# A change to a kernel

A Trainium2 kernel in raw Bass. Each change is traced through the code before it is run; then its result is given, and at the end why.

## The inputs

From the reference program:

~~~python
kernel_name = 'mk_lm_tower_d1_tok_ids256_r4_b7be50'
~~~

The reference program's inputs, by name, type and shape:

~~~text
x: int32 [2, 2048]
L0_tok_ple_table: float32 [32000, 512]
L0_attn_ln_g: float32 [64]
L0_attn_ln_b: float32 [64]
L0_attn_in_w: float32 [256, 64]
L0_attn_conv_w: float32 [128, 4]
L0_attn_conv_b: float32 [128]
L0_attn_out_w: float32 [64, 256]
L0_attn_f_in_w: float32 [256, 128]
L0_attn_f_conv_w: float32 [128, 4]
L0_attn_f_conv_b: float32 [128]
L0_attn_f_xproj_w: float32 [40, 128]
L0_attn_f_dt_w: float32 [128, 8]
L0_attn_f_dt_b: float32 [128]
L0_attn_f_Alog: float32 [128, 16]
L0_attn_f_D: float32 [128]
L0_attn_f_out_w: float32 [128, 128]
L0_attn_b_in_w: float32 [256, 128]
L0_attn_b_conv_w: float32 [128, 4]
L0_attn_b_conv_b: float32 [128]
L0_attn_b_xproj_w: float32 [40, 128]
L0_attn_b_dt_w: float32 [128, 8]
L0_attn_b_dt_b: float32 [128]
L0_attn_b_Alog: float32 [128, 16]
L0_attn_b_D: float32 [128]
L0_attn_b_out_w: float32 [128, 128]
L0_ffn_router_w: float32 [32, 64]
L0_ffn_router_b: float32 [32]
L0_ffn_W1: float32 [32, 64, 16]
L0_ffn_b1: float32 [32, 16]
L0_ffn_W2: float32 [32, 16, 64]
L0_ffn_b2: float32 [32, 64]
~~~

## The kernel

This version passes the check below. Parts that the changes do not touch are left out, as marked.

~~~python
from contextlib import ExitStack
import numpy as np
import concourse.bass as bass
from concourse import mybir
from concourse.alu_op_type import AluOpType as ALU
ACT = mybir.ActivationFunctionType
F32 = mybir.dt.float32
BF16 = mybir.dt.bfloat16
I32 = mybir.dt.int32
AX = mybir.AxisListType.X
P = 128
T = 512
NQ = 4
NR = 4
BIG = float(2.0 ** 120)
EPS = 1e-5
class Chain:
    def __init__(self, eng, sem):
        self.eng, self.sem, self.k = eng, sem, 0
    def mark(self, ins):
        ins.then_inc(self.sem, 1)
        self.k += 1
    def wait(self):
        self.eng.wait_ge(self.sem, self.k)
    def step(self, ins):
        self.mark(ins)
        self.wait()
def build(nc, ins, out):
# ... lines 29 to 31 left out
    DM = ins["L0_attn_ln_g"].shape[0]
# ... lines 33 to 35 left out
    E, _, H = ins["L0_ffn_W1"].shape
# ... lines 37 to 43 left out
    NBLK = E * H // P
# ... lines 45 to 75 left out
    dve_nth, pool_nth = {}, {}
# ... lines 77 to 92 left out
    with ExitStack() as ctx:
# ... lines 94 to 96 left out
        def sem(name):
            if name not in sems:
                sems[name] = ctx.enter_context(nc.semaphore(name))
            return sems[name]
        def wait(eng, name, value):
            if value > 0:
                eng.wait_ge(sem(name), value)
        ps = ctx.enter_context(nc.psum_tensor("ps", [P, 8, T], F32))
# ... lines 105 to 107 left out
        ident = sb("ident", [P, P])
# ... lines 109 to 115 left out
        XR = DM + E + 1
# ... lines 117 to 119 left out
        negA = sb("negA", [P, 2, NQ, NR])
        dt_b = sb("dt_b", [P, 2])
# ... lines 122 to 124 left out
        w1 = sb("w1", [XR, NBLK, P])
# ... lines 126 to 128 left out
        rank = sb("rank", [P, E])
# ... lines 130 to 133 left out
        ranki = sb("ranki", [P, E], I32)
# ... lines 135 to 139 left out
        st = sb("st", [P, NR, NQ, T])
        dtS = sb("dtS", [P, 2, NQ, T])
        duS = sb("duS", [P, 2, NQ, T])
        repB = sb("repB", [P, 2, 2, T])
        repC = sb("repC", [P, 2, NR, T])
        v_ = sb("v_", [P, T])
        e_ = sb("e_", [P, T])
        l_ = sb("l_", [P, T])
        dt = sb("dt", [P, T])
        du = sb("du", [P, T])
        bc_sb = sb("bc_sb", [2 * NS, T])
        ga = sb("ga", [P, T])
# ... lines 152 to 158 left out
        xfT = sb("xfT", [XR, 2, T])
# ... lines 160 to 165 left out
        def carve(at, *shape, rows=P):
            n = int(np.prod(shape))
            v = staging[0:rows, at:at + n]
            if len(shape) > 1:
                names = "abcd"[:len(shape)]
                v = v.rearrange(f"p ({' '.join(names)}) -> p {' '.join(names)}",
                                **{k: s for k, s in zip(names, shape)})
            return v, at + n
        in_w, a = carve(0, 2, DM)
        conv_w, a = carve(a, 3, 4)
        dir_w, a = carve(a, 2, 2, P)
        taps, a = carve(a, 2, 2, DM)
        dir_taps, a = carve(a, 2, 4, P)
        xbc, a = carve(a, 2, P, rows=2 * NS)
        xdt, a = carve(a, 2, P, rows=R)
        dt_w, a = carve(a, 2, R)
        dskip, a = carve(a, 2)
        dir_ow, a = carve(a, 2, P)
        out_w, a = carve(a, 4 * DM, rows=DM)
        router_w, a = carve(a, DM, rows=E)
        alog, a = carve(a, 2, NQ, NS)
        idx_f, a = carve(a, P, rows=TILES)
        idx_g, a = carve(a, P, rows=TILES)
# ... lines 189 to 194 stand in the diff
        def conv_wT(d, k):
            return wT[:, 2 + 4 * d + k, :]
        Y, SHORT, PRE, ZED, LONG = 3, 4, 5, 6, 7
        BANKS = {12: (PRE, LONG, PRE, LONG), 13: (PRE, LONG, PRE, LONG), 14: (PRE, 0, 1, 2), 15: (0, 1, 2, Y)}
        def out_bank(u):
            return SHORT if u == UNITS - 1 else PRE if u in BANKS else LONG
        lg_ps = ps[:, ZED, 256:256 + TC * E].rearrange("p (t e) -> p t e", e=E)
        eq_ps = ps[:, ZED, 384:384 + TC * E].rearrange("p (t e) -> p t e", e=E)
# ... lines 203 to 215 left out
        def decay_bank(u, r, q):
            return ps[:, (NQ * NR * u + NQ * r + q) % 3, :]
# ... lines 218 to 260 left out
        def _(sp):
# ... lines 262 to 271 left out
            def store_dt(u):
                sp.wait_ge(sem("dt_ready"), u + 1)
                sp.dma_start(dt_dram[u], dt[:]).then_inc(sem("dt_in_dram"), 16)
            def store_du(u):
                sp.wait_ge(sem("du_ready"), u + 1)
                sp.dma_start(du_dram[u], du[:]).then_inc(sem("du_in_dram"), 16)
            def first_half(h):
                two = slice(2 * h, 2 * h + 2)
                sp.wait_ge(sem("dt_in_dram"), 16)
                for m in range(4):
                    sp.dma_start(dtS[32 * m:32 * m + 32, 0, two],
                                 dt_dram[0].rearrange("(q d) t -> d q t", d=32)[:, two]).then_inc(sem(f"dt_first_{h}"), 16)
                sp.wait_ge(sem("du_in_dram"), 16)
                for m in range(4):
                    sp.dma_start(duS[32 * m:32 * m + 32, 0, two],
                                 du_dram[0].rearrange("(q d) t -> d q t", d=32)[:, two]).then_inc(sem(f"du_first_{h}"), 16)
            def load_dt(u):
                wait(sp, "decay_ready", NQ * NR * (u - 1))
# ... lines 290 to 293 left out
            def load_du(u):
                if u >= 2:
                    sp.wait_ge(sem("dbu_dve"), dve_nth[u - 2, NR - 1])
                if u >= 3:
                    sp.wait_ge(sem("dbu_pool"), pool_nth[u - 2, on_pool(u - 2)[-1]])
                sp.wait_ge(sem("du_in_dram"), 16 * (u + 1))
# ... lines 300 to 314 left out
            def load_C(u):
                wait(sp, "hc_ready", NR * (u - 1))
# ... lines 317 to 360 left out
        def _(pool):
# ... lines 362 to 366 left out
            pool.affine_select(out=ident[:], in_=ident[:], compare_op=ALU.not_equal, fill=1.0, base=0,
                               pattern=[[-1, P]], channel_multiplier=1).then_inc(sem("ident_ready"), 1)
# ... lines 369 to 377 left out
            def dt_times_x(u):
                pool.wait_ge(sem("dt_ready"), u + 1)
                wait(pool, "du_in_dram", 16 * u)
                pool.wait_ge(sem("x_ready"), u + 1)
                pool.tensor_tensor(du[:], dt[:], x_of(u), ALU.mult).then_inc(sem("du_ready"), 1)
            def input_product(u, r):
                pool.wait_ge(sem(f"duS_in_{u % 2}"), spread(u))
                pool.wait_ge(sem(f"repB_in_{u % 2}"), spread(u))
                wait(pool, "folded", NR * (u - 1) + r + 1)
                row = repB[:, u % 2, on_pool(u).index(r), :].unsqueeze(1).broadcast_to([P, NQ, T])
                pool.tensor_tensor(st[:, r], duS[:, u % 2], row, ALU.mult).then_inc(sem("dbu_pool"), 1)
            def by_c(u, r):
                if r == 0:
                    pool.wait_ge(sem(f"repC_in_{u % 2}"), 64 * (u // 2 + 1))
                pool.wait_ge(sem("scanned"), scan_nth(u, r, NQ - 1))
# ... lines 393 to 395 left out
                pool.tensor_tensor(st[:, r], st[:, r], row, ALU.mult).then_inc(sem("hc_ready"), 1)
# ... lines 397 to 399 left out
            ch.step(pool.memset(maskf, 0.0))
            fill_where(maskf.rearrange("p n (e h) -> p n e h", h=H),
                       [[-(P // H), NBLK], [-1, P // H], [0, H]], 0, -BIG)
            pool.iota(ranki[:], pattern=[[-1, E]], base=E, channel_multiplier=0).then_inc(sem("consts"), 1)
# ... lines 404 to 411 left out
            pool.wait_ge(sem("x_ready"), 1)
            for t in range(TB, TB + 4):
                gather(t)
            for u in range(UNITS):
                if u:
                    by_c(u - 1, NR - 1)
# ... lines 418 to 426 stand in the diff
                by_c(u, 0)
                by_c(u, 1)
                if u + 1 < UNITS:
                    input_product(u + 1, 0)
# ... lines 431 to 437 left out
            for q in range(NQ - 1):
                pool.wait_ge(sem("scanned"), scan_nth(u, NR - 1, q))
                pool.tensor_tensor(st[:, NR - 1, q], st[:, NR - 1, q], repC[:, u % 2, NR - 1, :], ALU.mult) \
                    .then_inc(sem("hc_ready"), 1)
        @block.tensor
        def _(pe):
            pe.wait_ge(sem("ident_ready"), 1)
            pe.wait_ge(sem("ids_clamped"), 1)
            pe.transpose(ps[:, 7, 0:TILES], idx_f, ident[0:TILES, 0:TILES]).then_inc(sem("idx_ps"), 1)
# ... lines 447 to 461 left out
            def way_b_weights():
# ... lines 463 to 470 left out
                pe.wait_ge(sem("wT_copied"), 7)
                turn(2, 0, xbc[:, 1])
                turn(2, P, dt_w[:, 1]).then_inc(sem("wT_ps"), 1)
            def dt_weights(d, copies):
                pe.wait_ge(sem("wT_copied"), copies)
                pe.matmul(ps[:, 2 if d else PRE, 2 * P:3 * P], xdt[:, d], dt_wT[:, d], start=True, stop=True) \
                  .then_inc(sem("dtproj_ps"), 1)
            def turn_chunk(n):
                pe.wait_ge(sem("u2_ready"), n + 1)
                wait(pe, "uT_ready", 2 * n)
                if n >= CB:
                    pe.wait_ge(sem("gate_ready"), n if n > CB else CB - 1)
                if n == 3:
                    pe.wait_ge(sem("bc_in_sbuf"), 2)
                for t in range(TC):
                    mm = pe.transpose(ps[:, LONG, t * P:t * P + P], flat(u2d[:, t]), ident[:])
                mm.then_inc(sem("turned"), 1)
            def x_chunk(n, bank):
                pe.wait_ge(sem("uT_ready"), 2 * n + 2)
                wait(pe, "act_ready", n if n >= CB else min(n, 2))
# ... lines 491 to 497 stand in the diff
                    pe.wait_ge(sem("u_added"), CB)
                c = n % CB
                for s in range(2):
                    mm = pe.matmul(ps[:, bank, :], wT[:, s, :], uT[:, c * T + 3 - 2 * s:c * T + 3 - 2 * s + T],
                                   start=(s == 0), stop=(s == 1))
# ... lines 503 to 509 stand in the diff
                    pe.wait_ge(sem("act_ready"), CB + 1 if n == CB - 1 else n + 1)
                    pe.wait_ge(sem("gate_ready"), n)
                c = n % CB
                pe.matmul(ps[:, bank, :], gate_wT[:], uT[0:DM, c * T + 3:c * T + 3 + T],
                          start=True, stop=True).then_inc(sem("gate_ps"), 1)
            def conv(u, bank):
# ... lines 516 to 523 stand in the diff
                    mm = pe.matmul(ps[:, bank, :], conv_wT(way(u), k), act_at(u, 6 - k if way(u) else k),
                                   start=(k == 0), stop=(k == 3))
                mm.then_inc(sem("conv_ps"), 1)
            def zed(u, bank, at):
                wait(pe, "z_ready", u)
                if u == 0:
                    pe.wait_ge(sem("act_ready"), 4)
                    pe.wait_ge(sem("wT_late"), 1)
# ... lines 532 to 538 left out
            def pre(u):
                pe.wait_ge(sem("x_ready"), u + 1)
                wait(pe, "dt_ready", u)
                pe.wait_ge(sem("dtproj_ready"), min(u, 1) + 1)
                pe.matmul(ps[:, PRE, :], dtproj[:, way(u), :], x_of(u), start=True, stop=True) \
                  .then_inc(sem("pre_ps"), 1)
            def sum_dt(u):
                pe.wait_ge(sem("sp_c"), u + 1)
                pe.matmul(ps[:, PRE, :], ident[:], l_[:], start=True, stop=False)
                pe.matmul(ps[:, PRE, :], minus[:], e_[:], start=False, stop=False)
                pe.matmul(ps[:, PRE, :], ident[:], v_[:], start=False, stop=True).then_inc(sem("dt_ps"), 1)
            def bc(u):
                pe.wait_ge(sem("x_ready"), u + 1)
                if u >= 2:
                    pe.wait_ge(sem("dbu_dve"), dve_nth[u - 2, 1 if u > 2 else NR - 1])
                elif u:
                    pe.wait_ge(sem("uT_ready"), 6)
                else:
                    pe.wait_ge(sem("wT_late"), 1)
                pe.matmul(ps[0:2 * NS, LONG if u == 1 else SHORT, :], wT[:, 15, 2 * NS * way(u):2 * NS * way(u) + 2 * NS], x_of(u),
                          start=True, stop=True).then_inc(sem("bc_ps"), 1)
            def b_rows(u, r):
                if r == 0:
# ... lines 562 to 568 stand in the diff
                        pe.wait_ge(sem("bc_in_sbuf"), 3)
                elif r == 2:
                    if u:
                        pe.wait_ge(sem("gated"), u)
                    else:
                        pe.wait_ge(sem("dbu_dve"), dve_nth[u, 1])
                elif u:
                    pe.wait_ge(sem("x0_added"), u)
                else:
                    pe.wait_ge(sem("dbu_dve"), dve_nth[u, 2])
                pe.matmul(ps[:, SHORT, :], Bw[:, way(u), r, :], x_of(u), start=True, stop=True) \
                  .then_inc(sem("b_ps"), 1)
            def skip_product(u):
# ... lines 582 to 588 stand in the diff
                    pe.matmul(ps[:, Y, :], nought[:], flat(Bw[:, 0]),
                              start=start, stop=False, skip_group_check=True)
            def write_nought(n, bank):
                for _ in range(n):
                    pe.matmul(ps[:, bank, :], nought[:], nought[:].unsqueeze(1).broadcast_to([P, TC, P]),
                              start=True, stop=True)
            def sum_states(u, r):
                pe.wait_ge(sem("hc_ready"), NR * u + r + 1)
                for q in range(NQ):
                    mm = pe.matmul(ps[32 * q:32 * q + 32, Y, :], fold[:], st[:, r, q],
                                   start=False, stop=(r == NR - 1), skip_group_check=True)
                mm.then_inc(sem("folded"), 1)
            def way_out(u):
# ... lines 602 to 604 left out
                elif u + 1 < UNITS:
                    pe.wait_ge(sem("dbu_dve"), dve_nth[u + 1, 1])
                else:
                    pe.wait_ge(sem("dbu_dve"), dve_nth[u, NR - 1])
                pe.matmul(ps[:, SHORT, :], wT[:, 12 + way(u), :], z_of(u), start=True, stop=True) \
                  .then_inc(sem("way_out"), 1)
            def partial(u):
                pe.wait_ge(sem("gated"), u + 1)
                if is_unit(u + 1) and 2 in on_dve(u + 1):
                    pe.wait_ge(sem("dbu_dve"), dve_nth[u + 1, 2])
# ... lines 615 to 637 left out
            def turn_choice(u):
# ... lines 639 to 643 left out
                else:
                    pe.wait_ge(sem("gate_ready"), NCH)
# ... lines 646 to 648 left out
            def free_bank(u, k):
                m = nth(u)
                if u < UNITS - 2:
                    if k == 0 and u == QUICK[0]:
                        pe.wait_ge(sem("dt_ready"), UNITS)
# ... lines 654 to 662 left out
                elif u < UNITS - 1:
                    if k == 0:
                        pe.wait_ge(sem("fin_ready"), m)
                    else:
                        pe.wait_ge(sem("scanned"), scan_nth(UNITS - 1, NR - 1, NQ - 1))
# ... lines 668 to 671 left out
            def hidden(u, k):
# ... lines 673 to 681 left out
                pe.matmul(ps[:, bank, :], w1[:, k, :], xfT_of(u), start=True, stop=True) \
                  .then_inc(sem("hidden_ps"), 1)
            def experts_out(u):
# ... lines 685 to 688 left out
                for k in range(NBLK + 1):
# ... lines 690 to 693 left out
                    for h in range(2):
                        half = slice(h * T // 2, (h + 1) * T // 2)
                        w, src = (w2[:, k, :], hid[:, k, half]) if k < NBLK else (b2[:], ohT[:, half])
                        mm = pe.matmul(ps[DM * h:DM * h + DM, bank, 0:T // 2], w, src, start=(k == 0),
                                       stop=(k == NBLK), skip_group_check=True)
                mm.then_inc(sem("moe_ps"), 1)
            def turn_back(u):
                pe.wait_ge(sem("moe_relu"), nth(u) + 1)
                for g in range(TC // 2):
# ... lines 703 to 708 stand in the diff
            turn_chunk(0)
            dt_weights(1, 9)
            write_nought(1, 0)
            x_chunk(0, 1)
            write_nought(1, 0)
            conv(0, 1)
# ... lines 715 to 738 stand in the diff
            pre(2)
            sum_states(0, 1)
            bc(2)
            b_rows(1, 1)
            sum_dt(2)
            for u in range(1, UNITS):
# ... lines 745 to 749 left out
                if 1 < u < UNITS:
                    b_rows(u, 1)
                if is_unit(u - 1):
                    add_nought(1)
# ... lines 754 to 826 left out
            for q in range(NQ):
                if q == 2:
                    logits(before)
                if q < NQ - 1:
                    pe.wait_ge(sem("hc_ready"), NR * UNITS + q)
# ... lines 832 to 854 left out
        def _(sc):
# ... lines 856 to 865 left out
            def decay_rates(d):
                sc.wait_ge(sem(f"way_in_{d}"), WAY[d])
                for m in range(4):
                    rows = slice(32 * m, 32 * m + 32)
                    sc.activation(negA[rows, d], alog[rows, d].rearrange("p q (r m) -> p q r m", m=4)[:, :, :, m],
                                  ACT.Exp).then_inc(sem("expA"), 1)
            def out_of_psum(dst, src, name="wT_copied"):
                sc.activation(dst, src, ACT.Copy).then_inc(sem(name), 1)
# ... lines 874 to 876 left out
            def rsqrt(n):
                w = 2 * TC if n < NCH else TC
                sc.wait_ge(sem("ln_var"), n + 1)
                sc.activation(lnr(n, 0, w), stat(n, 8, w), ACT.Ln).then_inc(sem("ln_log"), 1)
                sc.wait_ge(sem("ln_log"), n + 1)
                sc.activation(lnr(n, 1, w), lnr(n, 0, w), ACT.Exp, scale=-0.5).then_inc(sem("ln_rsqrt"), 1)
            def uT_chunk(n):
                sc.wait_ge(sem("turned"), n + 1)
                if n >= CB:
                    sc.wait_ge(sem("gate_ps"), n - CB + 1)
                at = (n % CB) * T
                for h in range(2):
                    rows = slice(DM * h, DM * h + DM)
                    sc.activation(uT[rows, at + 3 + h:at + 3 + h + T], ps[rows, LONG, :], ACT.Identity,
                                  scale=ln_g[rows, 0:1], bias=ln_b[rows, 0:1]).then_inc(sem("uT_ready"), 1)
            def act_silu(n, bank):
                sc.wait_ge(sem("x_ps"), n + 1)
                at = 3 + (n % CB) * T
                sc.activation(act[:, n // CB, at:at + T], ps[:, bank, :], ACT.Silu, bias=conv_b[:, 0:1]) \
                  .then_inc(sem("act_ready"), 1)
            def gate_silu(n, bank):
                sc.wait_ge(sem("gate_ps"), n + 1)
                sc.activation(gate[:, n * T:n * T + T], ps[:, bank, :], ACT.Silu).then_inc(sem("gate_ready"), 1)
            def conv_silu(u, bank):
                if u >= 4:
                    sc.wait_ge(sem("folded"), NR * (u - 4) + 1)
                    sc.wait_ge(sem("dbu_dve"), dve_nth[u - 4, NR - 1])
                sc.wait_ge(sem("conv_ps"), u + 1)
                sc.activation(x_of(u), ps[:, bank, :], ACT.Silu, bias=conv_b[:, 1 + way(u):2 + way(u)]) \
                  .then_inc(sem("x_ready"), 1)
# ... lines 907 to 911 left out
            def softplus_in(u):
                d = way(u)
                sc.wait_ge(sem("pre_ps"), u + 1)
                wait(sc, "dt_ready", u)
                sc.activation(v_[:], ps[:, PRE, :], ACT.Relu, bias=dt_b[:, d:d + 1]).then_inc(sem("sp_a"), 1)
                sc.activation(e_[:], ps[:, PRE, :], ACT.Abs, bias=dt_b[:, d:d + 1]).then_inc(sem("sp_a"), 1)
            def softplus_exp(u):
                sc.wait_ge(sem("sp_a"), 2 * u + 2)
                sc.activation(e_[:], e_[:], ACT.Exp, scale=-1.0).then_inc(sem("sp_e"), 1)
            def softplus_plus1(u):
                sc.wait_ge(sem("sp_e"), u + 1)
                sc.activation(ps[:, PRE, :], e_[:], ACT.Identity, bias=1.0).then_inc(sem("sp_w"), 1)
            def softplus_ln(u):
                sc.wait_ge(sem("sp_w"), u + 1)
                sc.activation(l_[:], ps[:, PRE, :], ACT.Ln).then_inc(sem("sp_l"), 1)
            def dt_out(u):
                sc.wait_ge(sem("dt_ps"), u)
                wait(sc, "dt_in_dram", 16 * u)
                sc.wait_ge(sem("du_ready"), u)
                sc.activation(dt[:], ps[:, PRE, :], ACT.Copy).then_inc(sem("dt_ready"), 1)
            def bc_out(u):
                sc.wait_ge(sem("bc_ps"), u + 1)
# ... lines 934 to 942 stand in the diff
                              scale=negA[:, way(u), q, r:r + 1]).then_inc(sem("decay_ready"), 1)
            def keep_last(u, r):
                if carries(u):
                    sc.wait_ge(sem("scanned"), scan_nth(u, r, NQ - 1))
                    sc.activation(carry[:, r, :], st[:, r, :, 0 if way(u) else T - 1], ACT.Copy) \
                      .then_inc(sem("carried"), 1)
            def new_x(u):
                sc.wait_ge(sem("attn_ps"), u + 1)
                sc.activation(x0_of(tile0(u)), ps[:, SHORT, 0:TC * DM].rearrange("p (t d) -> p t d", d=DM), ACT.Copy) \
                  .then_inc(sem("x0_added"), 1)
            def normed_out(u):
                sc.wait_ge(sem("xfT_ps"), nth(u) + 1)
                for h in range(2):
                    sc.activation(
                        xfT_of(u)[0:DM, :].rearrange("p (g h t) -> p g h t", h=2, t=P)[:, :, h],
                        ps[DM * h:DM * h + DM, ZED, 0:T // 2].rearrange("p (g t) -> p g t", t=P),
                        ACT.Copy).then_inc(sem("xfT_ready"), 1)
            def choice_mask(u):
                sc.wait_ge(sem("choice_ps"), nth(u) + 1)
                sc.activation(xfT_of(u)[DM:DM + E, :], ps[0:E, LONG, :], ACT.Identity, scale=-1.0, bias=1.0) \
                  .then_inc(sem("choiceT"), 1)
            def choice_rows(u):
                wait(sc, "moe_ps", nth(u))
                sc.activation(ohT[:], ps[0:E, LONG, :], ACT.Copy).then_inc(sem("choiceT"), 1)
# ... lines 967 to 969 left out
            def hidden_relu(u, k):
# ... lines 971 to 973 left out
                sc.activation(hid[:, k, :], ps[:, BANKS[u][k] if u in BANKS else LONG, :], ACT.Relu,
                              bias=b1[:, k:k + 1]).then_inc(sem("hidden"), 1)
# ... lines 976 to 1088 left out
            out_of_psum(dtproj[:, 0, :], ps[:, PRE, 2 * P:3 * P], "dtproj_ready")
# ... lines 1090 to 1093 left out
            uT_chunk(0)
            silu_tables()
            act_silu(0, 1)
            sc.wait_ge(sem("dtproj_ps"), 2)
            out_of_psum(dtproj[:, 1, :], ps[:, 2, 2 * P:3 * P], "dtproj_ready")
# ... lines 1099 to 1150 stand in the diff
                    softplus_exp(2)
                    softplus_plus1(2)
# ... lines 1153 to 1159 stand in the diff
                for p in range(NR * NQ):
                    decay(u, p // NQ, p % NQ)
                    between(u, p)
            last, before = UNITS - 1, UNITS - 2
            normed_out(before)
# ... lines 1165 to 1181 left out
        def _(dve):
# ... lines 1183 to 1185 left out
            ch.step(dve.tensor_scalar(idx_g, idx_f, 0.0, float(V), ALU.is_lt, ALU.mult))
            ch.step(dve.tensor_tensor(idx_g, idx_g, idx_f, ALU.add))
            ch.step(dve.tensor_scalar(idx_g, idx_g, 0.0, float(V - 1), ALU.max, ALU.min))
            dve.tensor_scalar(idx_f, idx_g, float(HID // DM), float(SLICE), ALU.mult, ALU.add) \
               .then_inc(sem("ids_clamped"), 1)
            dve.wait_ge(sem("idx_ps"), 1)
            dve.tensor_copy(idx[:], ps[:, 7, 0:TILES]).then_inc(sem("idx_ready"), 1)
            ch.mark(dve.memset(act[:, :, 0:3], 0.0))
            ch.mark(dve.memset(act[:, :, PADW - 3:PADW], 0.0))
            ch.wait()
# ... lines 1196 to 1201 stand in the diff
                                          conv_w[:, 0, k:k + 1], None, ALU.mult))
            ch.wait()
            dve.memset(lnrs[:], 0.0).then_inc(sem("taps_ready"), 1)
            def way_taps(d):
                dve.wait_ge(sem(f"way_in_{d}"), WAY[d])
                for k in range(4):
                    ch.mark(dve.tensor_scalar(dir_taps[:, d, k, :], dir_w[:, d, 0, :],
                                              conv_w[:, 1 + d, k:k + 1], None, ALU.mult))
                ch.wait()
                dve.tensor_scalar(skip[:, d, :], ident[:], dskip[:, d:d + 1], None, ALU.mult) \
                   .then_inc(sem("taps_ready"), 1)
            def wide(ap):
                return ap.unsqueeze(2).broadcast_to([P, TC, DM])
            def norm_sum(n, src):
                ch.wait()
                ch.mark(dve.tensor_reduce(stat(n, 0, TC), src, AX, ALU.add))
            def norm_centre(n, src):
                ch.wait()
                dve.scalar_tensor_tensor(xc[:, n % 2], wide(stat(n, 0, TC)), -1.0 / DM, src, ALU.mult, ALU.add) \
                   .then_inc(sem("centred"), 1)
            def norm_var(n):
                dve.wait_ge(sem("squared"), n + 1)
                ch.step(dve.tensor_reduce(stat(n, 4, TC), sq[:], AX, ALU.add))
                if n < NCH:
                    ch.step(dve.tensor_scalar(stat(n, 8 + TC, TC), stat(n, 4, TC), (1.0 + EPS) / DM, EPS * EPS,
                                              ALU.mult, ALU.add))
                dve.tensor_scalar(stat(n, 8, TC), stat(n, 4, TC), 1.0 / DM, EPS, ALU.mult, ALU.add) \
                   .then_inc(sem("ln_var"), 1)
            def norm_newton(n):
                w = 2 * TC if n < NCH else TC
                dve.wait_ge(sem("ln_rsqrt"), n + 1)
                dve.wait_ge(sem("ln_var"), n + 1)
                r = lnr(n, 1, w)
                ch.step(dve.tensor_tensor(stat(n, 16, w), stat(n, 8, w), r, ALU.mult))
                ch.step(dve.tensor_tensor(stat(n, 16, w), stat(n, 16, w), r, ALU.mult))
                ch.step(dve.scalar_tensor_tensor(stat(n, 24, w), stat(n, 16, w), -3.0, r, ALU.add, ALU.mult))
            def scaled(n, dst, k):
                return dve.scalar_tensor_tensor(dst, xc[:, n % 2], -0.5, wide(stat(n, 24 + TC * k, TC)),
                                                ALU.mult, ALU.mult)
            u_ps = ps[:, ZED, 0:TC * DM].rearrange("p (t d) -> p t d", d=DM)
            def start_u2(n):
                wait(dve, "turned", n)
                ch.mark(scaled(n, u2d[:, :, 0, :], 1))
                ch.wait()
                scaled(n, u2d[:, :, 1, :], 1).then_inc(sem("u2_ready"), 1)
            def start_residual(n):
                wait(dve, "u_added", n)
                ch.step(scaled(n, u_ps, 0))
                src = x0_of(TC * n)
                dve.tensor_tensor(src, u_ps, src, ALU.add).then_inc(sem("u_added"), 1)
            def log1p_error(u):
                dve.wait_ge(sem("sp_l"), u + 1)
                dve.scalar_tensor_tensor(e_[:], ps[:, PRE, :], -1.0, e_[:], ALU.add, ALU.subtract) \
                   .then_inc(sem("sp_c"), 1)
            def way_b_out():
                dve.wait_ge(sem("wT_ps"), 5)
                ch.mark(dve.tensor_copy(flat(wT[:, 6:10, :]), ps[:, 3, :]))
                ch.mark(dve.tensor_copy(flat(wT[:, 12:15, :]), ps[:, 4, 0:3 * P]))
# ... lines 1260 to 1270 stand in the diff
            def rates(d):
                dve.wait_ge(sem("expA"), 4 * d + 4)
                ch.wait()
                dve.tensor_scalar(negA[:, d].rearrange("p q r -> p (q r)"), negA[:, d].rearrange("p q r -> p (q r)"),
                                  -1.0, None, ALU.mult).then_inc(sem("rates_ready"), 1)
            def begin_norm(n):
                dve.wait_ge(sem(f"gathered_{n}"), 16 * TC)
                norm_sum(n, x0_of(TC * n))
                norm_centre(n, x0_of(TC * n))
            way_taps(0)
            way_taps(1)
            begin_norm(0)
            norm_var(0)
            norm_newton(0)
# ... lines 1285 to 1287 left out
            dve.wait_ge(sem("wT_copied"), 9)
            for d in range(2):
                ch.mark(dve.tensor_copy(Bw[:, d].rearrange("p r (m k) -> p (r m) k", k=32),
                                        wT[:, 15, 2 * NS * d:2 * NS * d + NS].unsqueeze(2)
                                        .broadcast_to([P, NS, 32])))
            ch.wait()
# ... lines 1294 to 1323 stand in the diff
                dve.tensor_tensor(st[:, r], duS[:, u % 2], row, ALU.mult).then_inc(sem("dbu_dve"), 1)
            def scan(u, r, q):
                if q == 0:
                    if u == 0 and r == 0:
                        pass
                    elif r in on_dve(u):
                        dve.wait_ge(sem("dbu_dve"), dve_nth[u, r])
# ... lines 1331 to 1334 left out
                order = slice(None, None, -1) if way(u) else slice(None)
                first = zero[:, 0:1] if starts(u) else carry[:, r, q:q + 1]
                dve.wait_ge(sem("decay_ready"), scan_nth(u, r, q))
                dve.tensor_tensor_scan(st[:, r, q, order], decay_bank(u, r, q)[:, order], st[:, r, q, order],
                                       first, ALU.mult, ALU.add).then_inc(sem("scanned"), 1)
            def y_by_z(u):
                dve.wait_ge(sem("folded"), NR * u + NR)
                dve.wait_ge(sem("z_ready"), u + 1)
                dve.tensor_tensor(z_of(u), ps[:, Y, :], z_of(u), ALU.mult).then_inc(sem("yz_ready"), 1)
            def by_gate(u):
                at = tile0(u) * P
                dve.wait_ge(sem("way_out"), u + 1)
                wait(dve, "attn_ps", u)
                dve.tensor_tensor(ga[:], ps[:, SHORT, :], gate[:, at:at + T], ALU.mult).then_inc(sem("gated"), 1)
# ... lines 1349 to 1357 left out
            def first_best():
                ch.wait()
                ch.step(dve.tensor_tensor(eq_ps, eq_ps, rank[:].unsqueeze(1).broadcast_to([P, TC, E]), ALU.mult))
                ch.mark(dve.tensor_reduce(mx[:, 1], eq_ps, AX, ALU.max))
            def choice(u):
                wait(dve, "choice_ps", nth(u))
                ch.wait()
                dve.tensor_tensor(oh[:], eq_ps, mx[:, 1].unsqueeze(2).broadcast_to([P, TC, E]), ALU.is_equal) \
                   .then_inc(sem("choice_ready"), 1)
            def finish(u):
                m = nth(u)
                dve.wait_ge(sem("moe_turned"), m + 1)
                wait(dve, "out_done", 16 * m)
# ... lines 1371 to 1375 left out
            def norm_first(n, src):
# ... lines 1377 to 1379 left out
                else:
                    dve.wait_ge(sem("x0_added"), LASTS[n - NCH] + 1)
                    wait(dve, "choice_ready", n - NCH)
# ... lines 1383 to 1389 left out
            def between(u, p):
# ... lines 1391 to 1431 left out
                if p == 10:
                    if u - 1 in QUICK:
                        norm_var(NCH + nth(u - 1))
                if p == 11:
                    if 2 <= u <= CB + 1:
                        start_residual(CB + u - 2)
                    if is_unit(u):
                        input_product(u, 3)
                    if u - 1 in QUICK:
                        norm_newton(NCH + nth(u - 1))
# ... lines 1442 to 1447 left out
                    if norm_a(u) is not None:
                        norm_centre(norm_a(u), norm_source(u))
                if p == 15:
                    if u - 2 in ENDS:
# ... lines 1452 to 1485 stand in the diff
                for p in range(NR * NQ):
                    scan(u, p // NQ, p % NQ)
                    between(u, p)
            last, before = UNITS - 1, UNITS - 2
            dve.wait_ge(sem("scanned"), scan_nth(last, NR - 1, NQ - 1))
            dve.wait_ge(sem(f"repC_in_{last % 2}"), 64 * (last // 2 + 1))
            dve.tensor_tensor(st[:, NR - 1, NQ - 1], st[:, NR - 1, NQ - 1], repC[:, last % 2, NR - 1, :], ALU.mult) \
# ... lines 1493 to 1501 left out
            norm_var(NCH + nth(last))
            norm_newton(NCH + nth(last))
# ... lines 1504 to 1528 left out
~~~

## The check

Each version is built for the chip and then run in the instruction-level simulator with its race detector on. The run must end, and the outputs must be finite and agree with the reference within bounds. A version can fail by a data race, a semaphore race, a deadlock, NaN or inf, wrong values, a read of memory that it has not written, or a refusal by the build. The simulator fills memory that was never written with NaN and refuses most reads of bytes that still belong to an earlier tile.

## Change 1, to the kernel above

~~~diff
--- before.py
+++ after.py
@@ -189,6 +189,7 @@
         dt_wT, a = carve(a, 2, P, rows=R)
         assert a <= 2 * NQ * T
         maskf, a = carve(3 * NQ * T, NBLK, P, rows=E)
+        sel, a = carve(a, NQ, P)
         assert a <= NR * NQ * T
         def flat(ap):
             return ap.rearrange("p a b -> p (a b)")
@@ -418,9 +419,10 @@
                 if u == 1:
                     dt_times_x(2)
                 if u == 0:
-                    pool.wait_ge(sem("dt_first_1"), 64)
+                    pool.wait_ge(sem("du_in_dram"), 16)
                     for t in range(TB + 4, TB + 12):
                         gather(t)
+                    pool.wait_ge(sem("du_spread"), NQ)
                     dt_times_x(1)
                 if 2 in on_pool(u):
                     input_product(u, 2)
@@ -491,7 +493,8 @@
                 if n == 0:
                     pe.wait_ge(sem("wT_copied"), 7)
                 if n == 1:
-                    pe.wait_ge(sem("x_ready"), 1)
+                    pe.wait_ge(sem("sp_l"), 1)
+                    pe.wait_ge(sem("sp_c"), 1)
                 if n == 2:
                     pe.wait_ge(sem("uT_ready"), 8)
                 if n == 3:
@@ -503,7 +506,7 @@
                 mm.then_inc(sem("x_ps"), 1)
             def gate_chunk(n, bank):
                 if n == 0:
-                    pe.wait_ge(sem("wT_copied"), 7)
+                    pe.wait_ge(sem("dt_ready"), 2)
                 elif n == 1:
                     pe.wait_ge(sem("x_ready"), 4)
                 else:
@@ -516,8 +519,8 @@
                 pe.wait_ge(sem("act_ready"), CB * batch(u) + (CB if way(u) else chunk(u) + 1))
                 if bank == PRE:
                     pe.wait_ge(sem("dt_ready"), u)
-                elif u == 1:
-                    pe.wait_ge(sem("dtproj_ready"), 2)
+                    if u == 2:
+                        pe.wait_ge(sem("gate_ready"), 1)
                 elif u == 3:
                     pe.wait_ge(sem("act_ready"), 3)
                 for k in range(4):
@@ -562,7 +565,7 @@
                     pe.wait_ge(sem("bc_in_sbuf"), 1)
                     pe.wait_ge(sem("rows_ready"), 1)
                 elif r == 1 and u == 0:
-                    pe.wait_ge(sem("dbu_dve"), dve_nth[u, 0])
+                    pe.wait_ge(sem("b_first"), 1)
                 elif r == 1:
                     pe.wait_ge(sem("dbu_dve"), dve_nth[u - 1, NR - 1])
                     if u == 1:
@@ -582,7 +585,7 @@
                 if u:
                     pe.wait_ge(sem("yz_ready"), u)
                 else:
-                    pe.wait_ge(sem("wT_late"), 1)
+                    pe.wait_ge(sem("dbu_dve"), dve_nth[u, 0])
                 pe.matmul(ps[:, Y, :], skip[:, way(u), :], x_of(u), start=True, stop=False, skip_group_check=True)
             def add_nought(n, start=False):
                 for _ in range(n):
@@ -703,6 +706,21 @@
                     mm = pe.transpose(ps[:, out_bank(u), T // 2 + g * P:T // 2 + g * P + P], moeT[:, g * P:g * P + P],
                                       ident[:])
                 mm.then_inc(sem("moe_turned"), 1)
+            def spread_dt(q):
+                pe.wait_ge(sem("dt_ready"), 1)
+                if q == 0:
+                    pe.wait_ge(sem("sel_ready"), 1)
+                    pe.wait_ge(sem("dtproj_ready"), 2)
+                if q == NQ - 1:
+                    pe.wait_ge(sem("scanned"), 1)
+                pe.matmul(ps[:, q % 3, :], sel[:, q], dt[:], start=True, stop=True).then_inc(sem("dt_spread"), 1)
+            def spread_du(q):
+                pe.wait_ge(sem("du_ready"), 1)
+                if q:
+                    pe.wait_ge(sem("dbu_first"), q)
+                else:
+                    pe.wait_ge(sem("wT_late"), 1)
+                pe.matmul(ps[:, Y, :], sel[:, q], du[:], start=True, stop=True).then_inc(sem("du_spread"), 1)
             dt_weights(0, 7)
             way_b_weights()
             write_nought(1, 0)
@@ -715,24 +733,32 @@
             pre(0)
             bc(0)
             write_nought(2, 0)
+            b_rows(0, 0)
+            spread_dt(0)
+            spread_du(0)
+            spread_dt(1)
             turn_chunk(1)
-            gate_chunk(0, 0)
-            b_rows(0, 0)
-            x_chunk(1, 1)
+            spread_dt(2)
+            spread_du(1)
+            x_chunk(1, PRE)
+            spread_du(2)
+            spread_dt(3)
             turn_chunk(2)
-            conv(1, 2)
+            spread_du(3)
+            b_rows(0, 1)
+            conv(1, PRE)
             pre(1)
             bc(1)
             skip_product(0)
-            add_nought(3)
+            add_nought(1)
             turn_chunk(3)
-            b_rows(0, 1)
+            b_rows(0, 2)
             sum_dt(1)
             x_chunk(2, LONG)
-            b_rows(0, 2)
+            gate_chunk(0, PRE)
+            b_rows(0, 3)
             x_chunk(3, ZED)
             conv(2, PRE)
-            b_rows(0, 3)
             sum_states(0, 0)
             zed(0, ZED, 0)
             conv(3, LONG)
@@ -934,9 +960,9 @@
                 wait(sc, "bc_in_dram", 16 * u)
                 sc.activation(bc_sb[:], ps[0:2 * NS, LONG if u == 1 else SHORT, :], ACT.Copy).then_inc(sem("bc_in_sbuf"), 1)
             def decay(u, r, q):
-                if u == 0 and r == 0:
+                if u == 0 and r == 1:
                     sc.wait_ge(sem(f"dt_first_{q // 2}"), 64)
-                elif r == 0 and q == 0:
+                elif u and r == 0 and q == 0:
                     sc.wait_ge(sem(f"dtS_in_{u % 2}"), spread(u))
                 wait(sc, "scanned", scan_nth(u, r, q) - 3)
                 sc.activation(decay_bank(u, r, q), dtS[:, u % 2, q], ACT.Exp,
@@ -1099,52 +1125,64 @@
             squares(1)
             conv_silu(0, 1)
             exp_ln_tables()
+            sc.wait_ge(sem("pre_ps"), 1)
+            sc.activation(e_[:], ps[:, PRE, :], ACT.Abs, bias=dt_b[:, 0:1]).then_inc(sem("abs_first"), 1)
+            sc.wait_ge(sem("abs_first"), 1)
+            sc.activation(e_[:], e_[:], ACT.Exp, scale=-1.0).then_inc(sem("sp_e"), 1)
+            sc.wait_ge(sem("sp_a"), 2)
+            softplus_plus1(0)
+            softplus_ln(0)
+            bc_out(0)
             squares(2)
             rsqrt(1)
-            softplus_in(0)
-            softplus_exp(0)
-            softplus_plus1(0)
-            softplus_ln(0)
+            sc.wait_ge(sem("b_ps"), 1)
+            sc.activation(ga[:], ps[:, SHORT, :], ACT.Copy).then_inc(sem("b_first"), 1)
+            sc.wait_ge(sem("rates_ready"), 1)
+            def first_decay(q):
+                sc.wait_ge(sem("dt_spread"), q + 1)
+                sc.activation(decay_bank(0, 0, q), ps[:, q % 3, :], ACT.Exp, scale=negA[:, 0, q, 0:1]) \
+                  .then_inc(sem("decay_ready"), 1)
+            first_decay(0)
+            first_decay(1)
+            uT_chunk(1)
             rsqrt(2)
-            bc_out(0)
+            first_decay(2)
             decay_rates(1)
-            uT_chunk(1)
+            first_decay(3)
             silu_tables()
-            gate_silu(0, 0)
-            act_silu(1, 1)
+            act_silu(1, PRE)
             uT_chunk(2)
             squares(3)
-            conv_silu(1, 2)
+            conv_silu(1, PRE)
             exp_ln_tables()
             rsqrt(3)
-            sc.wait_ge(sem("rates_ready"), 1)
             def first_unit(p):
-                if p == 1:
+                if p == 4:
                     softplus_in(1)
+                    softplus_exp(1)
+                if p == 5:
+                    softplus_plus1(1)
+                    softplus_ln(1)
+                if p == 6:
+                    keep_last(0, 0)
                     bc_out(1)
-                if p == 2:
-                    softplus_exp(1)
-                    softplus_plus1(1)
-                if p == 3:
-                    softplus_ln(1)
+                if p == 7:
                     uT_chunk(3)
-                if p == 5:
-                    keep_last(0, 0)
+                if p == 9:
                     dt_out(1)
-                if p == 6:
                     silu_tables()
                     act_silu(2, LONG)
+                    gate_silu(0, PRE)
                     act_silu(3, ZED)
                     exp_ln_tables()
-                if p == 9:
+                if p == 10:
                     keep_last(0, 1)
-                if p == 11:
+                if p == 13:
                     silu_tables()
                     conv_silu(2, PRE)
                     z_silu(0, ZED)
                     conv_silu(3, LONG)
                     exp_ln_tables()
-                if p == 13:
                     keep_last(0, 2)
                     softplus_in(2)
                 if p == 14:
@@ -1153,7 +1191,7 @@
                 if p == 15:
                     softplus_ln(2)
                     bc_out(2)
-            for p in range(NR * NQ):
+            for p in range(NQ, NR * NQ):
                 decay(0, p // NQ, p % NQ)
                 first_unit(p)
             for u in range(1, UNITS):
@@ -1196,6 +1234,10 @@
             ch.mark(dve.memset(nought[:], 0.0))
             ch.wait()
             dve.memset(uT[:, 0:4], 0.0).then_inc(sem("pads_ready"), 1)
+            dve.wait_ge(sem("ident_ready"), 1)
+            dve.tensor_copy(sel.rearrange("p q (m d) -> p q m d", d=32),
+                            ident[:].rearrange("p (q d) -> p q d", d=32).unsqueeze(2).broadcast_to([P, NQ, 4, 32])) \
+               .then_inc(sem("sel_ready"), 1)
             dve.wait_ge(sem("first_in"), FIRST)
             for k in range(4):
                 ch.mark(dve.tensor_scalar(taps[:, (3 - k) // 2, (3 - k) % 2, :], in_w[:, 0, :],
@@ -1260,11 +1302,14 @@
                 ch.wait()
                 dve.tensor_copy(wT[:, 11, :], ps[:, 4, 3 * P:4 * P]).then_inc(sem("wT_late"), 1)
             def first_softplus():
-                log1p_error(0)
+                dve.wait_ge(sem("sp_w"), 1)
+                dve.scalar_tensor_tensor(e_[:], ps[:, PRE, :], -1.0, e_[:], ALU.add, ALU.subtract) \
+                   .then_inc(sem("sp_c"), 1)
                 dve.wait_ge(sem("sp_c"), 1)
-                dve.tensor_tensor(l_[:], l_[:], e_[:], ALU.subtract).then_inc(sem("sp_log1p"), 1)
+                dve.tensor_tensor(v_[:], v_[:], e_[:], ALU.subtract).then_inc(sem("sp_log1p"), 1)
                 dve.wait_ge(sem("sp_log1p"), 1)
-                dve.tensor_tensor(dt[:], v_[:], l_[:], ALU.add).then_inc(sem("dt_ready"), 1)
+                dve.wait_ge(sem("sp_l"), 1)
+                dve.tensor_tensor(dt[:], l_[:], v_[:], ALU.add).then_inc(sem("dt_ready"), 1)
                 dve.wait_ge(sem("dt_ready"), 1)
                 dve.wait_ge(sem("x_ready"), 1)
                 dve.tensor_tensor(du[:], dt[:], x_of(0), ALU.mult).then_inc(sem("du_ready"), 1)
@@ -1294,30 +1339,29 @@
             dve.memset(zero[:], 0.0).then_inc(sem("rows_ready"), 1)
             rates(0)
             begin_norm(1)
-            norm_var(1)
-            begin_norm(2)
             ch.mark(dve.tensor_scalar(minus[:], ident[:], -1.0, None, ALU.mult))
-            ch.mark(dve.memset(xfT[DM:XR], 1.0))
             ch.mark(dve.memset(w1[XR - 1:XR], 0.0))
             ch.mark(dve.memset(router_wT[DM:DM + E, :], 0.0))
+            dve.wait_ge(sem("consts"), 1)
+            ch.mark(dve.tensor_copy(rank[:], ranki[:]))
+            ch.mark(dve.tensor_copy(w1[DM:DM + E], maskf))
+            norm_var(1)
+            ch.mark(dve.memset(xfT[DM:XR], 1.0))
+            begin_norm(2)
+            dve.wait_ge(sem("pre_ps"), 1)
+            dve.tensor_scalar(v_[:], ps[:, PRE, :], dt_b[:, 0:1], 0.0, ALU.add, ALU.max).then_inc(sem("sp_a"), 2)
+            dve.wait_ge(sem("sp_a"), 2)
+            first_softplus()
             norm_newton(1)
             start_u2(1)
             start_residual(1)
             norm_var(2)
-            first_softplus()
-            norm_newton(2)
-            start_u2(2)
-            start_residual(2)
-            begin_norm(3)
-            norm_var(3)
-            rates(1)
-            dve.wait_ge(sem("consts"), 1)
-            ch.mark(dve.tensor_copy(rank[:], ranki[:]))
-            ch.mark(dve.tensor_copy(w1[DM:DM + E], maskf))
-            ch.wait()
             def input_product(u, r):
                 if u:
                     dve.wait_ge(sem(f"duS_in_{u % 2}"), spread(u))
+                else:
+                    dve.wait_ge(sem("du_first_0"), 64)
+                    dve.wait_ge(sem("du_first_1"), 64)
                 dve.wait_ge(sem("b_ps"), dve_nth[u, r])
                 wait(dve, "folded", NR * (u - 1) + r + 1)
                 row = ps[:, SHORT, :].unsqueeze(1).broadcast_to([P, NQ, T])
@@ -1452,34 +1496,40 @@
                         finish(ENDS[u - 2])
                     if u - 2 in QUICK:
                         finish(u - 2)
-            def first_product(h):
-                two = slice(2 * h, 2 * h + 2)
-                dve.wait_ge(sem(f"du_first_{h}"), 64)
-                dve.wait_ge(sem("b_ps"), dve_nth[0, 0])
-                if h == 0:
+            def first_product(q):
+                dve.wait_ge(sem("du_spread"), q + 1)
+                if q == 0:
+                    dve.wait_ge(sem("b_first"), 1)
                     dve.wait_ge(sem("dtproj_ready"), 2)
                     dve.wait_ge(sem("wT_copied"), 9)
-                dve.tensor_tensor(st[:, 0, two], duS[:, 0, two], ps[:, SHORT, :].unsqueeze(1).broadcast_to([P, 2, T]),
-                                  ALU.mult).then_inc(sem("dbu_dve" if h else "dbu_first"), 1)
-                dve.wait_ge(sem("dbu_dve" if h else "dbu_first"), 1)
+                done = ("dbu_first", q + 1) if q < NQ - 1 else ("dbu_dve", 1)
+                dve.tensor_tensor(st[:, 0, q], ps[:, Y, :], ga[:], ALU.mult).then_inc(sem(done[0]), 1)
+                dve.wait_ge(sem(done[0]), done[1])
             def first_unit(p):
                 if p == 0:
+                    norm_newton(2)
+                    start_u2(2)
+                if p == 1:
+                    start_residual(2)
+                    begin_norm(3)
+                if p == 3:
+                    rates(1)
+                    norm_var(3)
+                    input_product(0, 1)
+                if p == 4:
                     norm_newton(3)
                     start_u2(3)
-                if p == 2:
+                if p == 5:
                     log1p_error(1)
                     start_residual(3)
-                if p == 3:
-                    input_product(0, 1)
-                if p == 5:
                     input_product(0, 2)
-                if p == 8:
+                if p == 9:
                     input_product(0, 3)
                 if p == 15:
                     log1p_error(2)
             for p in range(NR * NQ):
-                if p in (0, 2):
-                    first_product(p // 2)
+                if p < NQ:
+                    first_product(p)
                 scan(0, p // NQ, p % NQ)
                 first_unit(p)
             for u in range(1, UNITS):
~~~

### Trace

1. The hunks, in order.
- `sel` is carved behind `maskf`, inside `st[:,3]`.
- Pool: the `dt_first_1` wait becomes `du_in_dram` 16, and `du_spread` NQ is added before `dt_times_x(1)`.
- `x_chunk(1)` waits `sp_l` 1 and `sp_c` 1. `gate_chunk(0)` waits `dt_ready` 2. `conv(2)` waits `gate_ready` 1, and `conv(1)` loses `dtproj_ready`.
- `b_rows(0,1)` waits `b_first`; `skip_product(0)` waits `dbu_dve` 1.
- New `spread_dt` (banks 0-2) and `spread_du` (bank Y=3); the PE order changes.
- `decay`: the `dt_first` waits move to r=1.
- ScalarE prologue: new first softplus, a copy into `ga`, `first_decay`, and a new `first_unit` schedule.
- DVE: builds `sel`, computes `v_` with `sp_a` +2, has a new `first_softplus`, moves setup work, and runs `first_product` per q.

2. Space and life of `sel`. `maskf` starts at 3·4·512 = 6144 and takes NBLK·128; `sel` takes 512. With NBLK=4 the end is 7168 ≤ 8192. The first overwriter is `input_product(0, 3)` at p=9. DVE has by then passed `du_spread` 4 in `first_product(3)` and `decay_ready` 4, which follows `dt_spread` 4. All PE reads are finished.

3. Value of the spread. `sel[k,q,32m+d] = ident[k,32q+d]`, so the product gives row 32m+d = `dt[32q+d]`. That is the layout of `dtS[32m+d, q]` made by the DMA. `sel_ready` follows `ident_ready`, and PE waits for it at q=0. Values agree.

4. Banks of `spread_dt`. q=0,1,2 write banks 0,1,2. Bank 1 was last read by `conv_silu(0,1)`, and `pre(0)` already waited `x_ready` 1. Bank 2 held dtproj 1; `dtproj_ready` 2 covers it. q=3 reuses bank 0 after `scanned` 1. `first_decay` rewrites the same bank after `dt_spread` q+1. `decay(0,1,0)` uses bank 4%3=1 and waits `scanned` 5-3=2, the scan of bank 1. Every reuse is ordered.

5. Bank Y. `spread_du(0)` waits `wT_late`, which follows the DVE copy of bank 3 through `ch.wait()`. q=1..3 wait `dbu_first` q, incremented by the product that read the bank. `skip_product(0)` waits `dbu_dve` 1, the fourth product.

6. Could `dt` or `du` be overwritten under PE? `dt_out(1)` sits on ScalarE behind `first_decay(3)`, hence behind `dt_spread` 4, and waits `dt_in_dram` 16 and `du_ready` 1. `dt_times_x(1)` on Pool waits `du_spread` 4, with `du_in_dram` 16 inside it. Both are closed.

7. First softplus. ScalarE writes `e_` with Abs, waits `abs_first`, then Exp gives `sp_e`. DVE writes `v_` and adds 2 to `sp_a`. `softplus_plus1(0)` overwrites PRE after `sp_a` 2 and `sp_e` 1, so both reads are finished. DVE rewrites `e_` after `sp_w` 1, when plus1 has read it. The sum is l + (v - err), the old value rearranged. `softplus_in(1)` waits `dt_ready` 1 before replacing `v_`.

8. Is the +2 legal? The Trainium skill's overview says compute semaphores go by 1. The printed code has no other compute increment of 2. Whether the builder enforces it is not shown, so this stays a risk. The count itself fits: unit 1 waits for 4 after two more increments.

9. PRE is read by two engines at once. ScalarE's Abs and DVE's `tensor_scalar` both wait only `pre_ps` 1; ScalarE's Ln and DVE's error both wait only `sp_w` 1. The Trainium skill's PSUM page says even two reads of one bank and quadrant collide on the chip. No bytes are written in either pair, so a detector of conflicting accesses has nothing unordered with a write. The next writers wait for both sides: plus1 by `sp_a` and `sp_e`, and `x_chunk(1, PRE)` by `sp_l` and `sp_c`. This is a real hardware hazard, but whether the simulator counts it is not printed.

10. PRE afterwards. `act_silu(1, PRE)` gives `act_ready` 2, assuming `conv(1)` needs chunk 1 as its place implies. `conv(1, PRE)` then writes, `conv_silu` gives `x_ready` 2, `pre(1)` writes, `sum_dt(1)` waits `sp_c` 2, and `dt_out(1)` gives `dt_ready` 2. `gate_chunk(0, PRE)` waits that; `gate_silu` gives `gate_ready` 1, which `conv(2, PRE)` waits. The chain is whole.

11. SHORT. `bc_out(0)` precedes `b_rows(0,0)` by `bc_in_sbuf` 1. The only reader of that result is the copy to `ga`, which sets `b_first`. `b_rows(0,1)` waits it. `b_rows(0,2)` and `(0,3)` wait `dbu_dve` 2 and 3. `ga` is next written by `by_gate` on DVE, after DVE's own completed product waits.

12. Deadlock, prologue. DVE emits `begin_norm(2)` before `pre_ps`, so ScalarE's `squares(2)` can end. `norm_newton(1)` needs `rsqrt(1)`, which needs only `ln_var` 2. PE `turn_chunk(1)` gets `u2_ready` 2. ScalarE `uT_chunk(1)` follows `first_decay(1)`, and PE issues `spread_dt(1)` before `turn_chunk(1)`. `norm_newton(2)` at p=0 needs `rsqrt(2)`, which waits for nothing later on DVE.

13. Deadlock, p=1..3. `begin_norm(3)` at p=1 feeds `squares(3)`. `conv(1, PRE)` follows `spread_du(3)`, which needs `dbu_first` 3 from p=2. `rsqrt(3)` needs `norm_var(3)` at p=3; DVE reaches it with `decay_ready` 4 and `expA` 8. It progresses.

14. Deadlock, p=5..9. DVE at p=5 waits `b_ps` 3; PE needs `turn_chunk(3)`, so `bc_in_sbuf` 2 from ScalarE p=6. That decay waits `dt_first_1` 64 and `scanned` 4 only. `dt_out(1)` at p=9 needs `scanned` 7 before it, given after DVE p=5. PE `b_rows(0,3)` needs `dbu_dve` 3, and `x_chunk(3)` needs `u_added` 4, both from p=5. ScalarE's order LONG, PRE, ZED matches PE's. p=13 finds conv 2, zed 0 and conv 3 issued.

15. Moved reads. `input_product(0,1)` waits both `du_first` semaphores. `decay(0,1,q)` waits `dt_first_0` and `dt_first_1`. Staging: `alog` reads end by `expA` 8 before `st[:,1]` is written. `maskf` is copied after `consts` 1, which Pool sets before its `x_ready` wait. `dt_b`'s load sits in left-out lines; DVE waited `way_in_0` and `way_in_1` in `way_taps`.

16. No unordered write, starved wait or wrong value was found. The riskiest new access is DVE's read of PRE beside ScalarE's; later writers are closed by `sp_a` 2 and by `sp_l` plus `sp_c`. The double read and the increment of 2 leave some chance of B or H. The forecast is a pass.

Verdict before the run: it passes the check (chance of passing: 70 in 100).

### Result

The version failed with a data race.

~~~text
PsumBankConflict: PSUM bank conflict (core 0): DVE READ(ps) and the earlier Activation READ(ps) both use PSUM bank 5, partitions 0-31, and nothing orders them: the earlier instruction is Activation instruction #41 and engine DVE is only synchronized with Activation instructions through #40.
Prior Instruction I-2597 : ACT Activation wait:S[pre_ps]>=1 out=[dt.float32@e__set:[[512, 128], [1, 512]]] in=[dt.float32@ps_set+2560:[[4096, 128], [1, 512]], dt.float32@dt_b_set:[[2, 128], [1, 1]], 1, 0] func=ActivationFunctionType.Abs  update:S[abs_first]++1
Current Instruction I-4030 : DVE TensorScalarPtr out=[dt.float32@v__set:[[512, 128], [1, 512]]] in=[dt.float32@ps_set+2560:[[4096, 128], [1, 512]], dt.float32@dt_b_set:[[2, 128], [1, 1]], 0] op0=AluOpType.add reverse0=False op1=AluOpType.max reverse1=False apply_transpose=False is_tensor_scalar_addr=False is_scalar_tensor_tensor=False is_tensor_tensor_scan=False negate_second_output=False  update:S[sp_a]+=2
~~~

## Trying a fix

Step 9 found it: Activation #41 (Abs) and DVE's `tensor_scalar` both read bank 5, `PRE`, on `pre_ps` 1, while DVE is synchronized only through #40. It also named the Ln/error pair. DVE must wait `abs_first` 1, then `sp_l` 1; both signals already exist.

~~~diff
--- before.py
+++ after.py
@@ -1303,5 +1303,5 @@
                 dve.tensor_copy(wT[:, 11, :], ps[:, 4, 3 * P:4 * P]).then_inc(sem("wT_late"), 1)
             def first_softplus():
-                dve.wait_ge(sem("sp_w"), 1)
+                dve.wait_ge(sem("sp_l"), 1)
                 dve.scalar_tensor_tensor(e_[:], ps[:, PRE, :], -1.0, e_[:], ALU.add, ALU.subtract) \
                    .then_inc(sem("sp_c"), 1)
@@ -1309,5 +1309,4 @@
                 dve.tensor_tensor(v_[:], v_[:], e_[:], ALU.subtract).then_inc(sem("sp_log1p"), 1)
                 dve.wait_ge(sem("sp_log1p"), 1)
-                dve.wait_ge(sem("sp_l"), 1)
                 dve.tensor_tensor(dt[:], l_[:], v_[:], ALU.add).then_inc(sem("dt_ready"), 1)
                 dve.wait_ge(sem("dt_ready"), 1)
@@ -1350,4 +1349,5 @@
             begin_norm(2)
             dve.wait_ge(sem("pre_ps"), 1)
+            dve.wait_ge(sem("abs_first"), 1)
             dve.tensor_scalar(v_[:], ps[:, PRE, :], dt_b[:, 0:1], 0.0, ALU.add, ALU.max).then_inc(sem("sp_a"), 2)
             dve.wait_ge(sem("sp_a"), 2)
~~~

Each DVE read of `PRE` now follows the ScalarE read beside it, and `sp_a` and `sp_c` still hold back the next writers. Abs and Ln need nothing that DVE issues after the new waits, so no cycle appears; `sp_l` 2 follows `dt_ready` 1. Counts and space are unchanged. The remaining risk is a second bank conflict or an ordering in left-out lines that the first stop hid. Chance of passing: 82 in 100.

The patched version passed the check.

The pass confirms that both orders together satisfy the check; neither wait was tested alone, and the patched version was not run on a chip. It cures the fault, giving up the overlap of Abs with DVE's first read and of Ln with the error term. "DVE must wait" is too strong: ScalarE's Ln could wait `sp_c` 1 instead. "Nothing that DVE issues after the new waits" is false across the pair: Ln needs `sp_a` 2, issued after the `abs_first` wait. There is still no cycle, because that read comes before the `sp_l` wait and Abs does not need it. The message reports only the Abs pair; the Ln pair follows from the code.

## Why change 1 failed

The rule comes from the Trainium skill's PSUM page and from the message: two different engines may not access one bank and quadrant together, two reads included.

Before the change `softplus_in(0)` did both first reads on ScalarE, and `log1p_error(0)` waited `sp_l`, after the Ln.

A chip can be harmed too: that page measures `PSUM_COLLISION` and wrong read data for ScalarE-read with VectorE-read when the accesses overlap.

The trace in hindsight. Step 9 found both pairs, then let them go: "No bytes are written in either pair, so a detector of conflicting accesses has nothing unordered with a write." It assumed without support that the detector judges only pairs with a write, although the skill page cited in the same step counts read against read as a collision. The check's failure list does not name a PSUM bank conflict, so step 9 was right that the simulator's treatment was not printed, but that gave no ground for assuming it lets such a pair pass.

Step 16 repeated the error: among races it counted only an "unordered write", and ranked as a residual risk a pair of reads that the code plainly leaves unordered.

Step 8 kept the increment of 2 on `sp_a` as a possible refusal. The patched version still has `.then_inc(sem("sp_a"), 2)`, so the build and the simulator accept it; that settles nothing about the chip. The bank reuse counts in step 4, `scanned` 1 and 5-3=2, hold on recount.

To carry over. When a change moves an access of a PSUM bank to another engine, or weakens the wait before it, look for an order between it and every other engine's access of the same bank and quadrant. A shared wait on the producer leaves two reads free to collide, and read against read counts.
